# A change to a kernel

A Trainium2 kernel in raw Bass for eight cores. Each change is traced through the code before it is run; then its result is given, and at the end why.

## The inputs

From the reference program:

~~~python
kernel_name = 'mk_cond_seq_d1_seqx_r2_6d04ed'
~~~

The reference program's inputs, by name, type and shape, before any split over the cores:

~~~text
x: float32 [16, 512, 512]
cond_1024: float32 [16, 512]
L0_cond_ln1_w: float32 [512]
L0_cond_ln1_b: float32 [512]
L0_cond_ln2_w: float32 [512]
L0_cond_ln2_b: float32 [512]
L0_cond_wq: float32 [512, 512]
L0_cond_bq: float32 [512]
L0_cond_wk: float32 [512, 512]
L0_cond_bk: float32 [512]
L0_cond_wv: float32 [512, 512]
L0_cond_bv: float32 [512]
L0_cond_wo: float32 [512, 512]
L0_cond_bo: float32 [512]
L0_cond_wt_attn: float32 [512, 1024]
L0_cond_bt_attn: float32 [1024]
L0_cond_wt_ffn: float32 [512, 1024]
L0_cond_bt_ffn: float32 [1024]
L0_cond_w1: float32 [512, 2048]
L0_cond_b1: float32 [2048]
L0_cond_w2: float32 [2048, 512]
L0_cond_b2: float32 [512]
~~~

## The kernel

This version passes the check below. Parts that the changes do not touch are left out, as marked.

~~~python
from contextlib import ExitStack
import concourse.bass as bass
from concourse import mybir
ALU = mybir.AluOpType
ACT = mybir.ActivationFunctionType
AX = mybir.AxisListType
F32 = mybir.dt.float32
F32R = mybir.dt.float32r
P = 128
HI, LO = 0, 1
PASSES = [(HI, HI), (HI, LO), (LO, HI)]
Q_LO, Q_HI, K_HI, K_LO = range(4)
STACK_PARTS = [slice(Q_HI, K_HI + 1), slice(Q_LO, K_HI + 1, 2), slice(Q_HI, K_LO + 1, 2)]
EPS = 1e-5
DMA = 16
VECS = ("ln1_w", "ln1_b", "ln2_w", "ln2_b", "bq", "bk", "bv", "bt_attn", "bt_ffn", "b1")
def r(ap):
    return ap.bitcast(F32R)
def wait(eng, sem, value):
    if value > 0:
        eng.wait_ge(sem, value)
def conditioned_layer(nc, x, condT_in, vecs, wq, wk, wv, wo, bo, wt_attn, wt_ffn, w1, w2, b2, out):
    NB, T, D = x.shape
    KF = w1.shape[0]
    HD = 32
    NH = D // HD
    TT = T // P
    KD = D // P
    HG = P // HD
    NG = NH // HG
    RING = 8
    SUB = 4
    VW = 2 * HD + 1
    HALF = D // 2
# ... lines 35 to 43 left out
    def at(name, shape, offset):
        return nc.alloc_sbuf_tensor_at(name, shape, F32, offset=offset)
# ... lines 46 to 50 left out
    def sb(name, shape):
        n = 4
        for s in shape[1:]:
            n *= s
        return at(name, shape, take(n))
# ... lines 56 to 61 stand in the diff
    minus_half = sb("minus_half", [P, TT])
    stats = sb("stats", [P, TT, 6])
    mean_var = sb("mean_var", [P, TT, 2])
    neg_mean = sb("neg_mean", [P, TT])
    var_eps = sb("var_eps", [P, TT])
    rstd = sb("rstd", [P, TT])
    xz = sb("xz", [P, TT, D])
    xt = sb("xt", [P, T])
# ... lines 70 to 75 stand in the diff
    W_BYTES, FRING, RAW = 2 * KD * D * 4, 5, 4
    AHEAD = 3
    assert FRING == AHEAD + 2
    qkv_place = take(3 * W_BYTES)
    w_at = {n: at(f"w_{n}", [P, 2, KD, D], qkv_place + i * W_BYTES) for i, n in enumerate("kqv")}
    w_at["o"] = w_o
    w1_ring = at("w1_ring", [P, FRING, 2, KD, P], qkv_place)
    w2_ring = at("w2_ring", [P, FRING, 2, D], qkv_place + FRING * 2 * D * 4)
    raw = at("raw", [P, RAW, D], qkv_place + 2 * FRING * 2 * D * 4)
    assert 2 * FRING * 2 * D * 4 + RAW * D * 4 <= 3 * W_BYTES
    TILE = T * 4
    p_place, pf_place, halves_place, attnT_place = take(8 * TILE), take(4 * TILE), take(4 * TILE), take(8 * TILE)
    p_hi = at("p_hi", [P, 4, T], p_place)
    p_lo = at("p_lo", [P, 4, T], p_place + 4 * TILE)
    p_full = at("p_full", [P, 4, T], pf_place)
# ... lines 91 to 106 stand in the diff
    head_ones = sb("head_ones", [P, P])
# ... lines 108 to 113 stand in the diff
    zrows = staging
    lnT, fnT = [attnT, xnT], [xnT, attnT]
    hid, hid_full = p_hi, p_full
    with ExitStack() as whole:
        def sem(name):
            return whole.enter_context(nc.semaphore(name))
        st_pair, s_pair = (whole.enter_context(nc.psum_tensor(f"{name}_pair", [P, 2, 512], F32)) for name in ("st", "s"))
        ps = [pair[:, e, :] for pair in (st_pair, s_pair) for e in range(2)]
# ... lines 122 to 133 stand in the diff
        moments_done, rstd_done, z_done = sem("moments_done"), sem("rstd_done"), sem("z_done")
        x_turned, xt_copied, xn_hi, xn_lo = sem("x_turned"), sem("xt_copied"), sem("xn_hi"), sem("xn_lo")
        qk_ready, qk_hi, qk_lo = sem("qk_ready"), sem("qk_hi"), sem("qk_lo")
        stack_landed = [sem(f"stack_landed{i}") for i in range(RING)]
        v_ready, v_hi, v_lo = sem("v_ready"), sem("v_hi"), sem("v_lo")
        o_ready = sem("o_ready")
        s_ready, max_done = sem("s_ready"), sem("max_done")
        neg_turned, neg_copied = sem("neg_turned"), sem("neg_copied")
        neg_landed = [sem(f"neg_landed{i}") for i in range(2)]
        st_ready, exp_done, av_done = sem("st_ready"), sem("exp_done"), sem("av_done")
        split_dve, split_pool = sem("split_dve"), sem("split_pool")
        u_copied, halves_added, normed = sem("u_copied"), sem("halves_added"), sem("normed")
        halves_landed = [sem(f"halves_landed{i}") for i in range(2)]
        sum_landed = [sem(f"sum_landed{i}") for i in range(2)]
        recip_full, recip_hi, recip_done = sem("recip_full"), sem("recip_hi"), sem("recip_done")
        recip_row_landed, recip_spread = sem("recip_row_landed"), sem("recip_spread")
        head_ones_step = sem("head_ones_step")
        attn_hi, attn_lo = sem("attn_hi"), sem("attn_lo")
        resid_landed, resid_ready, res_done = sem("resid_landed"), sem("resid_ready"), sem("res_done")
        fstats_done, fmv_done, fmoments_done = sem("fstats_done"), sem("fmv_done"), sem("fmoments_done")
        frstd_done, fz_done, f_turned = sem("frstd_done"), sem("fz_done"), sem("f_turned")
        ft_copied, fn_hi, fn_lo, b2_added = sem("ft_copied"), sem("fn_hi"), sem("fn_lo"), sem("b2_added")
        fw_landed = [sem(f"fw_landed{i}") for i in range(RAW)]
# ... lines 157 to 164 stand in the diff
                 ("k", 0, 3, whole_slot(3)), ("q", 0, 3, whole_slot(4)), ("v", 0, 3, whole_slot(5)),
                 ("o", -1, 0, [24, 25, 27]), ("o", -1, 1, [28, 30, 31]), ("o", -1, 2, [33, 34, 36]),
                 ("o", -1, 3, [37, 38, 40]), ("k", 1, 0, whole_slot(9)), ("q", 1, 0, whole_slot(10)),
# ... lines 168 to 174 stand in the diff
                return SPREAD[i]
            return FIRST.get((kind, n), slots) if b == -1 else slots
# ... lines 177 to 183 stand in the diff
                return 18
            return unit_slots(b, i)[-1] + 1
        TURNS = sorted([(36 if t == 8 else SUB * t + 1, "neg", (t + 2) // NH, (t + 2) % NH // 2) for t in range(0, NH, 2)]
                       + [(23, "x", 1, 0), (27, "x", 1, 1), (30, "x", 1, 2), (34, "x", 1, 3)]
                       + [(50, "f", -1, 0), (51, "f", -1, 1), (53, "f", -1, 2), (54, "f", -1, 3)]
                       + [(32, "recip", 0, 0), (46, "recip", 0, 1), (62, "recip", 0, 2), (14, "recip", -1, 3)])
        ATTN_AT = [{37: (0, 0), 51: (0, 1)}, {3: (-1, 2), 18: (-1, 3), 47: (0, 0), 54: (0, 1)}]
# ... lines 191 to 202 stand in the diff
        FW_SPLIT_AT = {52: 0, 57: 2, 58: 1, 60: 3, 62: 4}
        FIRST_ORDER = [0, 2, 1, 3, 4, 5]
# ... lines 205 to 208 left out
        O_STEP = {4 + n: n for n in range(TT)}
        RES_STEP = {5 + n: n for n in range(TT)}
# ... lines 211 to 220 stand in the diff
        RESID_AT = {4: 0, 6: 1, 8: 2, 10: 3}
        MOMENTS2_AT, ROWS2_AT = 44, [47, 47, 48, 48]
        UNMAXED = NH * NB - 4
        def halves_for(bb, g):
# ... lines 225 to 230 stand in the diff
            return n % SUB in POOL_KT[n // 64]
        def tile_split(eng, n):
# ... lines 233 to 239 left out
        def bank_freed(b, i):
            freed = {"k": qk_lo, "q": qk_lo, "v": v_lo, "o": res_done}
# ... lines 242 to 286 left out
        def out_projection(pe, bank, n, part):
            for m in range(4 * part, 4 * part + 4):
                g, j = m // 3, m % 3
                a, c = PASSES[j]
                last = pe.matmul(bank[:], r(attnT[:, a, g, n * P:(n + 1) * P]), r(w_o[:, c, g, :]),
# ... lines 292 to 301 left out
        with nc.Block() as block:
            @block.tensor
            def _(pe):
# ... lines 305 to 320 stand in the diff
                    if part == 0:
# ... lines 322 to 325 left out
                    if kind in "qk":
                        if kind == "k" and n == 0:
                            wait(pe, xn_lo, KD * bb + part + 1)
                        for j, (a, c) in enumerate(PASSES):
                            last = pe.matmul(bank[:], r(w_at[kind][:, a, part, n * P:(n + 1) * P]),
# ... lines 331 to 334 left out
                    elif kind == "v":
                        half, tile = n // 2, 2 * (n % 2) + part // 2
                        o = bank[:, (part // 2) * HALF:(part // 2 + 1) * HALF]
                        for k in (2 * (part % 2), 2 * (part % 2) + 1):
                            for j, (a, c) in enumerate(PASSES):
                                last = pe.matmul(o, r(lnT[bb][:, a, k, tile * P:(tile + 1) * P]),
                                                 r(w_at["v"][:, c, k, half * HALF:(half + 1) * HALF]),
                                                 start=(k == 0 and j == 0), stop=(k == KD - 1 and j == 2))
                        if part == 3:
                            last.then_inc(v_ready, 1)
                    else:
                        if n == 0 and part == 0:
                            wait(pe, attn_lo, NG * (bb + 1))
                        last = out_projection(pe, bank, n, part)
                        if part == 2:
                            last.then_inc(o_ready, 1)
                def attend(b, live, tau):
                    rel, h, kt = lagging(tau, 3)
                    if rel in live:
# ... lines 354 to 360 stand in the diff
                            if last_heads:
# ... lines 362 to 368 left out
                def up(i, parts=range(KD)):
# ... lines 370 to 377 left out
                    for k in parts:
                        if c == 0:
                            wait(pe, fn_lo, KD * b + k + 1)
                        for j, (a, d) in enumerate(PASSES):
                            last = pe.matmul(HB[i % 2][:], r(w1_ring[:, i % FRING, a, k, :]), r(fnT[b][:, d, k, :]),
# ... lines 383 to 389 left out
                def one_pass(b, live):
# ... lines 391 to 393 left out
                    for tau in range(64):
# ... lines 395 to 403 left out
                        if rel in live and tau % 2 == 0:
# ... lines 405 to 407 left out
                            for e in range(2):
                                pe.matmul(S[e][:], r(stack[0:96, 0, h % RING, (s + e) * P:(s + e + 1) * P]),
                                          r(stack[0:96, 1, h % RING, :]), start=True, stop=True).then_inc(s_ready, 1)
                        if s == 2:
                            attend(b, live, tau)
                        for i, (_, rel, _, _) in enumerate(UNITS):
                            for part, slot in enumerate(unit_slots(b, i)):
                                if slot == tau and rel in live:
                                    project(b, i, part)
                        for i, (when, kind, rel, n) in enumerate(TURNS):
                            if when != tau or rel not in live or (kind == "x" and b == -1):
                                continue
# ... lines 420 to 431 stand in the diff
                                bank = f_bank(n) if kind == "f" else TR
                                if bank is TR:
# ... lines 434 to 436 left out
                                    wait(pe, ft_copied, n - 1)
# ... lines 438 to 448 stand in the diff
                            up(*UP_AT[tau])
# ... lines 450 to 468 stand in the diff
                    wait(pe, hid_lo, i + 1)
# ... lines 470 to 474 left out
                    for q in range(TT):
                        if c == 0 and b:
                            wait(pe, acc_read, TT * (b - 1) + q + 1)
                        for j, (a, d) in enumerate(PASSES):
                            last = pe.matmul(ACC[q][:], r(hid[:, 2 * (i % 2) + a, q * P:(q + 1) * P]),
# ... lines 480 to 485 left out
                for i in range(STEPS + 1):
# ... lines 487 to 498 left out
                    if i in O_STEP:
# ... lines 500 to 504 left out
                        for part in range(3):
                            last = out_projection(pe, TB[n % 2], n, part)
                        last.then_inc(o_ready, 1)
                    if i in TURN_STEP:
# ... lines 509 to 513 left out
                        for q in range(TT):
                            last = pe.transpose(TB[f % 2][:, q * P:(q + 1) * P], zrows[:, q, f * P:(f + 1) * P], ident[:])
                        last.then_inc(f_turned, 1)
            @block.scalar
            def _(act):
                def round_weight(n, h):
                    hi, _, words = w_piece(n, h)
                    act.wait_ge(w_landed[n, h], DMA)
                    act.activation(r(hi), words, ACT.Copy).then_inc(w_hi_done, 1)
                def round_fw(j):
                    hi, _, words = fw_piece(j)
# ... lines 525 to 528 left out
                        downs(act, j // 2 - FRING + 1)
# ... lines 530 to 540 stand in the diff
                    if kind in "qk":
# ... lines 542 to 550 stand in the diff
                        wait(act, av_done, 64 * bb - 32 if n < 2 else 64 * bb)
                        k, h = 2 * (n % 2), 8 * (n // 2)
                        act.activation(r(v_op[:, k:k + 2, h:h + 8, 0:HD]),
                                       bank[:].rearrange("p (k h e) -> p k h e", k=2, h=8), ACT.Copy).then_inc(v_hi, 1)
                def copy_u(bb, h):
                    wait(act, av_done, 64 * bb + SUB * h + 4)
                    wait(act, halves_landed[h % 2], 2 * DMA * (8 * bb + h // 2))
                    wait(act, sum_landed[h % 2], DMA * (8 * bb + h // 2))
                    act.activation(u_sb[:, h % 2, :], u_bank(NH * bb + h)[0:VW, :], ACT.Copy).then_inc(u_copied, 1)
                def attention_hi(bb, g):
# ... lines 561 to 565 left out
                    act.activation(r(attnT[:, HI, g, :]), halves_for(bb, g)[:, 0, :], ACT.Identity,
                                   bias=vec[:, col["bv"] + g:col["bv"] + g + 1]).then_inc(attn_hi, 1)
                def modulate_second(b, f, bank):
                    wait(act, f_turned, KD * b + f + 1)
                    wait(act, st_ready, 64 * NB - 16)
                    act.activation(f_mod[:, f, :], bank[:], ACT.Identity, bias=mod[:, 1, 1, f, b:b + 1],
                                   scale=mod[:, 1, 0, f, b:b + 1]).then_inc(ft_copied, 1)
                def one_pass(b, live):
                    if b == 0:
                        act.wait_ge(w_lo_done, len(W_PIECES))
                    for tau in range(64):
                        t, s = tau // SUB, tau % SUB
                        for when, kind, rel, n in TURNS:
# ... lines 579 to 585 left out
                            elif kind == "x" and b >= 0:
                                wait(act, x_turned, KD * bb + n + 1)
                                wait(act, xn_lo, KD * bb + n)
                                act.activation(xt[:], TR[:], ACT.Identity, bias=mod[:, 0, 1, n, bb:bb + 1],
                                               scale=mod[:, 0, 0, n, bb:bb + 1]).then_inc(xt_copied, 1)
                        for when, kind, rel, f in TURNS:
                            if kind == "f" and when + F_LAG == tau and rel in live:
                                if f == 0:
                                    act.wait_ge(mod_done, 2)
                                modulate_second(b + rel, f, f_bank(f))
                        if 0 in live:
# ... lines 597 to 599 left out
                            act.activation(r(p_hi[:, tau % 4, :]), ST[tau % 2][:], ACT.Exp, scale=SCALE)
# ... lines 601 to 603 left out
                                copy_u(b + rel, h)
# ... lines 605 to 612 stand in the diff
                            if evacuated_at(b, i) == tau and rel in live and kind != "o":
# ... lines 614 to 617 left out
                def modulate_first(f):
# ... lines 619 to 629 stand in the diff
                modulate_first(2)
                modulate_first(3)
                passes(one_pass)
                for i in range(STEPS):
# ... lines 634 to 637 left out
                    if i < 2:
                        tile_split(act, 64 * NB - SUB + i)
                    act.activation(hid_full[:, i % 2, :], HB[i % 2][:], ACT.Gelu,
                                   bias=vec[:, col["b1"] + i % KF:col["b1"] + i % KF + 1]).then_inc(gelu_done, 1)
# ... lines 642 to 645 left out
                    if i + AHEAD < STEPS:
                        round_fw(2 * (i + AHEAD))
# ... lines 648 to 669 stand in the diff
                    dve.tensor_tensor(r(lo), words, hi, ALU.subtract).then_inc(fw_lo, 1)
                def split_first_fw(j):
                    hi, lo, words = fw_piece(j)
                    dve.wait_ge(fw_landed[j % RAW], DMA * (j // RAW + 1))
                    dve.tensor_copy(r(hi), words).then_inc(fw_hi_first, 1)
                    dve.wait_ge(fw_hi_first, FIRST_ORDER.index(j) + 1)
                    dve.tensor_tensor(r(lo), words, hi, ALU.subtract).then_inc(fw_lo_first, 1)
                def split_turned(hi_done, lo_done, to, b, f, tile):
                    dve.tensor_copy(r(to[:, HI, f, :]), tile[:]).then_inc(hi_done, 1)
                    wait(dve, hi_done, KD * b + f + 1)
                    dve.tensor_tensor(r(to[:, LO, f, :]), tile[:], to[:, HI, f, :], ALU.subtract).then_inc(lo_done, 1)
# ... lines 681 to 693 left out
                def evacuate(b, i):
                    kind, rel, n, _ = UNITS[i]
                    bank, bb = G[i % 2], b + rel
# ... lines 697 to 704 stand in the diff
                        dve.tensor_tensor(r(v_op[:, k:k + 2, h:h + 8, HD:2 * HD]),
                                          bank[:].rearrange("p (k h e) -> p k h e", k=2, h=8),
                                          v_op[:, k:k + 2, h:h + 8, 0:HD], ALU.subtract).then_inc(v_lo, 1)
                    else:
                        residual(bb, n, bank)
                def split_probabilities(b, live, tau):
                    rel, h, kt = lagging(tau, 1)
                    n = 64 * (b + rel) + SUB * h + kt
                    if rel in live and not splits_on_pool(n):
                        wait(dve, exp_done, n + 1)
                        dve.tensor_tensor(r(p_lo[:, kt, :]), p_full[:, kt, :], p_hi[:, kt, :],
                                          ALU.subtract).then_inc(split_dve, 1)
# ... lines 717 to 736 left out
                def one_pass(b, live):
                    for tau in range(64):
# ... lines 739 to 766 left out
                        for when, kind, rel, f in TURNS:
# ... lines 768 to 775 left out
                            elif kind == "f" and tau == when + F_LAG + 1:
# ... lines 777 to 780 left out
                                split_turned(fn_hi, fn_lo, fnT[bb], bb, f, f_mod[:, f, :])
# ... lines 782 to 785 left out
                            reciprocals(b + rel, g)
# ... lines 787 to 794 stand in the diff
                            if i == 0:
                                dve.wait_ge(frstd_done, 1)
                                for h in range(NH - HG, NH):
                                    wait(dve, stack_landed[h % RING], 3 * DMA * 2 * NB)
                            dve.tensor_scalar(zrows[:, i, :], res[0][:, i, :], neg_mean[:, i:i + 1], rstd[:, i:i + 1],
                                              ALU.add, ALU.mult).then_inc(fz_done, 1)
# ... lines 801 to 808 left out
                for i in range(TT):
# ... lines 810 to 819 stand in the diff
                        split_probabilities(NB, {-1}, 0)
                    if i in DONE_STEP:
                        b = DONE_STEP[i]
                        for q in range(TT):
                            wait(dve, acc_ready, TT * b + q + 1)
                            wait(dve, b2_added, TT * b + q + 1)
                            dve.tensor_tensor(res[b][:, q, :], ACC[q][:], res[b][:, q, :], ALU.add).then_inc(acc_read, 1)
# ... lines 827 to 858 left out
            def _(pool):
# ... lines 860 to 868 left out
                def normal_rows(i, rows_in, rows_out, z):
                    pool.tensor_scalar(rows_out[:, i, :], rows_in[:, i, :], neg_mean[:, i:i + 1], rstd[:, i:i + 1],
                                       ALU.add, ALU.mult).then_inc(z, 1)
                def second_rows(bb, i):
                    if i == 0:
                        for h in range(NH - HG, NH):
                            wait(pool, stack_landed[h % RING], 3 * DMA * 2 * NB)
                        wait(pool, f_turned, KD * bb)
                    normal_rows(i, res[bb], zrows, fz_done)
# ... lines 878 to 884 stand in the diff
                    pool.tensor_tensor(res[bb][:, i, :], res[bb][:, i, :], b2_b[:], ALU.add).then_inc(b2_added, 1)
                def split_probabilities(b, live, tau):
                    rel, h, kt = lagging(tau, 1)
                    n = 64 * (b + rel) + SUB * h + kt
                    if rel in live and splits_on_pool(n):
                        wait(pool, exp_done, n + 1)
                        pool.tensor_tensor(r(p_lo[:, kt, :]), p_full[:, kt, :], p_hi[:, kt, :],
                                           ALU.subtract).then_inc(split_pool, 1)
                def split_weight(n, h):
                    hi, lo, words = w_piece(n, h)
                    pool.wait_ge(w_hi_done, W_PIECES.index((n, h)) + 1)
                    pool.tensor_tensor(r(lo), words, hi, ALU.subtract).then_inc(w_lo_done, 1)
                def add_halves(bb, g):
                    for i in range(2):
# ... lines 899 to 904 stand in the diff
                                   pattern=[[-1, P]], channel_multiplier=1).then_inc(ident_done, 1)
                pool.memset(head_ones_raw[:], 0.0).then_inc(head_ones_step, 1)
                for part in range(2):
                    pool.wait_ge(head_ones_step, part + 1)
                    pool.affine_select(out=head_ones_raw[:], in_=head_ones_raw[:], compare_op=ALU.not_equal,
                                       fill=1.0, base=-ROW - HG * part, pattern=[[-1, HG], [0, HD]],
# ... lines 911 to 948 left out
            def _(sp):
                def heads_out(bb, h):
                    j, g = h % HG, h // HG
                    wait(sp, u_copied, NH * bb + h + 1)
                    wait(sp, recip_done, NG * bb + g)
                    sp.dma_start(sums[16 * j:16 * j + 16, :], u_sb[2 * HD:VW, h % 2, :]).then_inc(sum_landed[h % 2], DMA)
                    if j == 0 and (bb, g) == (NB - 1, 2):
                        wait(sp, qk_ready, 2 * KD * NB)
                        wait(sp, v_ready, 4 * NB)
                    elif j == 0:
                        wait(sp, attn_lo, NG * bb + g - 1)
# ... lines 960 to 969 stand in the diff
                    for part in range(2):
                        sp.dma_start(rows[ROW + HG * part:ROW + HG * (part + 1), 1, :],
                                     recips[:, 1 + part, :]).then_inc(recip_row_landed, DMA)
                def load_fw(j):
                    i, c = j // 2, j // 2 % KF
                    if j >= RAW:
                        fw_split(sp, j - RAW)
                    words = raw[:, j % RAW, :]
                    if j % 2 == 0:
                        sp.dma_start(words.rearrange("p (k n) -> p k n", k=KD), w1[c]).then_inc(fw_landed[j % RAW], DMA)
# ... lines 980 to 985 left out
                def one_pass(b, live):
                    for tau in range(64):
# ... lines 988 to 994 left out
                        for when, kind, rel, n in TURNS:
                            if kind == "neg" and when + 2 == tau and rel in live:
                                bb = b + rel
                                wait(sp, neg_copied, 8 * bb + n + 1)
                                h = 2 * n % RING
                                sp.dma_start(stack[96:97, 0, h:h + 2, :].rearrange("a h t -> a (h t)"), rows[ROW:ROW + 2 * TT, 0, n % 2 * P:(n % 2 + 1) * P]
                                             ).then_inc(neg_landed[n % 2], DMA)
                        for rel, h in STACK_AT[b].get(tau, ()):
                            if rel not in live:
                                continue
                            bb, g, j = b + rel, h // HG, h % HG
                            wait(sp, qk_lo, 2 * KD * bb + 2 * g + 2)
# ... lines 1007 to 1013 stand in the diff
                                heads_out(b + rel, h)
                        if tau - 1 in RECIP_AT and RECIP_AT[tau - 1][0] in live:
                            recip_rows(b + RECIP_AT[tau - 1][0], RECIP_AT[tau - 1][1])
                        if b == NB - 1 and tau in FW_LOAD_AT:
                            if FW_LOAD_AT[tau] == 0:
                                wait(sp, qk_ready, 2 * KD * NB)
                                wait(sp, v_ready, 4 * NB)
                            load_fw(FW_LOAD_AT[tau])
# ... lines 1022 to 1040 stand in the diff
                        load_fw(RAW + 3)
                        heads_out(NB - 1, NH - 2)
# ... lines 1043 to 1048 left out
                    if i == 4:
                        wait(sp, attn_lo, NG * NB)
                        sp.dma_start(res[1], x_v[1]).then_inc(resid_landed, DMA)
# ... lines 1052 to 1062 left out
def kernel(**inputs):
# ... lines 1064 to 1067 left out
    D = x.shape[2]
# ... lines 1069 to 1080 left out
    for core in range(CORES):
# ... lines 1082 to 1088 left out
~~~

## The check

Each version is built for the chip and then run in the instruction-level simulator with its race detector on. The run must end, and the outputs must be finite and agree with the reference within bounds. A version can fail by a data race, a semaphore race, a deadlock, NaN or inf, wrong values, a read of memory that it has not written, or a refusal by the build. The simulator fills memory that was never written with NaN and refuses most reads of bytes that still belong to an earlier tile.

## Change 1, to the kernel above

~~~diff
--- before.py
+++ after.py
@@ -56,6 +56,7 @@
     ident = sb("ident", [P, P])
     vec = sb("vec", [P, n_vec])
     condT = sb("condT", [P, KD, NB])
+    t_sum = sb("t_sum", [P, 2, 2, KD, NB])
     one_plus = sb("one_plus", [P, 2, KD, NB])
     shift_part = sb("shift_part", [P, 2, 2, KD, NB])
     mod = sb("mod", [P, 2, 2, KD, NB])
@@ -70,6 +71,7 @@
     xnT_place = take(2 * KD * T * 4)
     xnT = at("xnT", [P, 2, KD, T], xnT_place)
     staging = sb("staging", [P, 4, T])
+    ones_row = sb("ones_row", [1, P])
     bo_b = sb("bo_b", [P, D])
     b2_b = sb("b2_b", [P, D])
     w_o = sb("w_o", [P, 2, KD, D])
@@ -91,16 +93,16 @@
     u_place = take(2 * TILE)
     u_sb = at("u_sb", [VW, 2, T], u_place)
     rows = at("rows", [P, 2, T], u_place)
+    bias_rows = at("bias_rows", [1, 2, D], u_place)
     ROW = 96
     halves = at("halves", [P, 2, 2, T], halves_place)
     third_halves = at("third_halves", [P, 2, T], qkv_place + (FRING - 1) * 2 * D * 4)
     attnT = at("attnT", [P, 2, NG, T], attnT_place)
     wt_raw = [[at(f"wt_raw_attn{h}", [P, KD, D], p_place + h * 4 * TILE) for h in range(2)],
-              [at(f"wt_raw_ffn{h}", [P, KD, D], xnT_place + h * 4 * TILE) for h in range(2)]]
+              [at(f"wt_raw_ffn{h}", [P, KD, D], xnT_place + (1 - h) * 4 * TILE) for h in range(2)]]
     w_raw = {"k": at("w_raw_k", [P, 2, KD, HALF], pf_place), "q": at("w_raw_q", [P, 2, KD, HALF], halves_place),
-             "v": at("w_raw_v", [P, 2, KD, HALF], p_place), "o": at("w_raw_o", [P, 2, KD, HALF], p_place + 4 * TILE)}
-    recip_b = sb("recip_b", [P, T])
-    t_rows = [[at(f"t_rows_attn{h}", [NB, D], attnT_place + h * TILE) for h in range(2)], [xt, recip_b]]
+             "v": at("w_raw_v", [P, 2, KD, HALF], xnT_place), "o": at("w_raw_o", [P, 2, KD, HALF], p_place + 4 * TILE)}
+    staging_second = at("staging_second", [P, 4, T], xnT_place + 4 * TILE)
     sums = sb("sums", [HG * 16, T // 16])
     recips = sb("recips", [HG * 16, 3, T // 16])
     head_ones_raw = sb("head_ones_raw", [P, P])
@@ -108,6 +110,7 @@
     neg_max = sb("neg_max", [P, 2, 2, TT])
     stack_place = take(2 * RING * T * 4)
     stack = at("stack", [P, 2, RING, T], stack_place)
+    xt_second = at("xt_second", [P, T], stack_place)
     f_mod = at("f_mod", [P, KD, T], stack_place)
     v_op = sb("v_op", [P, TT, NH, VW])
     res = [xz, halves[:].rearrange("p g c t -> p (g c) t")]
@@ -122,12 +125,13 @@
         ps += [whole.enter_context(nc.psum_tensor(f"ps{i}", [P, 512], F32)) for i in range(4, 8)]
         ST, S, G, TR, U = ps[0:2], ps[2:4], ps[4:6], ps[6], ps[7]
         ACC, HB, TB = ps[0:4], ps[4:6], ps[6:8]
-        vec_landed, cond_landed, bias_landed = sem("vec_landed"), sem("cond_landed"), sem("bias_landed")
+        vec_landed, cond_landed, bias_landed = sem("vec_landed"), sem("cond_landed"), [sem(f"bias_landed{i}") for i in range(2)]
+        row_ones_done, bias_spread, bias_copied = sem("row_ones_done"), sem("bias_spread"), sem("bias_copied")
         wt_landed = [[[sem(f"wt_landed{i}_{h}_{k}") for k in range(0, KD, 2)] for h in range(2)] for i in range(2)]
         w_landed = {(n, h): sem(f"w_landed_{n}{h}") for n in "kqvo" for h in range(2)}
         x0_landed = [sem(f"x0_landed{i}") for i in range(2)]
         ident_zero, ident_done, half_done, ones_done = sem("ident_zero"), sem("ident_done"), sem("half_done"), sem("ones_done")
-        t_ready, t_copied, t_turned = sem("t_ready"), sem("t_copied"), sem("t_turned")
+        t_ready, t_summed = sem("t_ready"), sem("t_summed")
         mod_step, mod_done = sem("mod_step"), sem("mod_done")
         w_hi_done, w_lo_done = sem("w_hi_done"), sem("w_lo_done")
         x_landed, stats_done, mv_done = sem("x_landed"), sem("stats_done"), sem("mv_done")
@@ -157,8 +161,8 @@
         fw_hi_first, fw_lo_first, fw_hi, fw_lo = sem("fw_hi_first"), sem("fw_lo_first"), sem("fw_hi"), sem("fw_lo")
         h_ready, gelu_done, hid_hi, hid_lo = sem("h_ready"), sem("gelu_done"), sem("hid_hi"), sem("hid_lo")
         down_done, acc_ready, acc_read, out_stored = sem("down_done"), sem("acc_ready"), sem("acc_read"), sem("out_stored")
-        W_PIECES = [("k", 0), ("q", 0), ("v", 0), ("k", 1), ("q", 1), ("v", 1), ("o", 0), ("o", 1)]
-        W_SPLIT_AT = {36: ("v", 0), 41: ("k", 1), 45: ("q", 1), 47: ("v", 1), 48: ("o", 0), 49: ("o", 1)}
+        W_PIECES = [("k", 0), ("q", 0), ("v", 0), ("k", 1), ("v", 1), ("q", 1), ("o", 0), ("o", 1)]
+        W_SPLIT_AT = {36: ("v", 0), 41: ("k", 1), 45: ("v", 1), 49: ("q", 1), 51: ("o", 0), 54: ("o", 1)}
         def whole_slot(t):
             return [SUB * t + s for s in range(SUB)]
         UNITS = [("k", 0, 2, whole_slot(0)), ("q", 0, 2, whole_slot(1)), ("v", 0, 2, whole_slot(2)),
@@ -168,7 +172,7 @@
                  ("v", 1, 0, whole_slot(11)), ("k", 1, 1, whole_slot(12)), ("q", 1, 1, whole_slot(13)),
                  ("v", 1, 1, [55, 57, 59, 60])]
         SPREAD = [[0, 1, 3, 4], [5, 6, 8, 9], [11, 12, 14, 15], [16, 17, 18, 19], [20, 22, 23, 24], [26, 28, 30, 31]]
-        FIRST = {("v", 0): [44, 44, 45, 45], ("k", 1): [46] * SUB, ("q", 1): [47] * SUB, ("v", 1): [56, 57, 59, 61]}
+        FIRST = {("v", 0): [44, 44, 45, 45], ("k", 1): [46] * SUB, ("q", 1): [47] * SUB, ("v", 1): [49, 50, 51, 52]}
         def unit_slots(b, i):
             kind, _, n, slots = UNITS[i]
             if b == 0 and i < len(SPREAD):
@@ -177,7 +181,7 @@
         def evacuated_at(b, i):
             kind, rel, n, _ = UNITS[i]
             if b == -1 and n == 1 and kind in "kq":
-                return 54 + (kind == "q")
+                return 47 + (kind == "q")
             if (kind, rel, n) == ("k", 1, 1):
                 return 53
             if (kind, rel, n) == ("k", 0, 3) and b:
@@ -191,12 +195,12 @@
         RECIP_AT = {23: (0, 0), 39: (0, 1), 55: (0, 2), 7: (-1, 3)}
         STACK_LATE = {45: [(1, 0)], 47: [(1, 1)], 48: [(1, 2)], 49: [(1, 3)], 57: [(1, 4)], 58: [(1, 5)], 60: [(1, 6)]}
         STACK_AT = {-1: {45: [(1, 0)], 47: [(1, 1)], 48: [(1, 2)], 49: [(1, 3)],
-                         56: [(1, 4)], 60: [(1, 5)], 61: [(1, 6)], 62: [(1, 7)]},
+                         52: [(1, 4)], 56: [(1, 5)], 60: [(1, 6)], 62: [(1, 7)]},
                     0: STACK_LATE | {12: [(0, 8)], 13: [(0, 9)], 14: [(0, 10)], 16: [(0, 11)],
                                      26: [(0, 12)], 27: [(0, 13)], 29: [(0, 14)], 32: [(0, 15)]},
                     1: {0: [(0, 7)], 10: [(0, 8)], 11: [(0, 9)], 13: [(0, 10)], 16: [(0, 11)],
                         26: [(0, 12)], 27: [(0, 13)], 29: [(0, 14)], 32: [(0, 15)]}}
-        WARM_UP = 15
+        WARM_UP = 28
         STEPS = NB * KF
         FIRST_PIECES = 2 * AHEAD
         FW_LOAD_AT = {40: 0, 41: 1, 42: 2, 43: 3, 53: 4, 60: 5, 61: 6}
@@ -211,10 +215,10 @@
         STATS_STEP = {6 + n: n for n in range(TT)}
         TURN_STEP = {10 + f: f for f in range(KD)}
         DONE_STEP = {KF + 1: 0, STEPS: 1}
-        CONDITION_AT = {slot: (1 - i // KD, i % KD) for i, slot in enumerate((49, 51, 52, 54, 55, 57, 58, 60))}
-        T_COPY_AT, T_TURN_AT, MODULATION_AT = {55: 1, 61: 0}, {62: 1, 63: 0}, 63
-        T_BANKS = [[ps[4], ps[5]], [ps[0], ps[1]]]
-        MOD_BANK = [[ps[7][:, 0:KD * NB], ps[6][:, 0:KD * NB]], [ps[7][:, h * KD * NB:(h + 1) * KD * NB] for h in range(2)]]
+        WT_LOAD_AT = {1: 1, 5: 0}
+        CONDITION_AT = {11: (1, [0]), 12: (1, [1]), 13: (1, [2]), 14: (1, [3]), 19: (0, [0, 1]), 20: (0, [2, 3])}
+        SCALE_AT, SHIFT_AT = 15, 21
+        MOD_BANK = [[ps[7], ps[6]], [ps[6], ps[6]]]
         POOL_KT = [(3,), (1, 3)]
         ADD_HALVES_AT = {27: (0, 0), 43: (0, 1), 59: (0, 2), 11: (-1, 3)}
         MOMENTS_AT, ROWS_AT = 15, {16: 0, 17: 1, 19: 2, 20: 3}
@@ -225,6 +229,8 @@
             return third_halves if (bb, g) == (NB - 1, 2) else halves[:, g % 2]
         def f_bank(f):
             return TR if f % 2 == 0 else G[1]
+        def staging_for(bb, g):
+            return staging_second if (bb, g) == (0, 1) else staging
         def u_bank(head):
             return S[0] if head >= UNMAXED and head % 2 == 0 else U
         def splits_on_pool(n):
@@ -305,16 +311,11 @@
                 def condition(i, h, k):
                     if k % 2 == 0:
                         pe.wait_ge(wt_landed[i][h][k // 2], DMA)
-                    last = pe.matmul(T_BANKS[i][h][0:NB, :], condT[:, k, :], wt_raw[i][h][:, k, :],
-                                     start=(k == 0), stop=(k == KD - 1))
+                    for f in range(KD):
+                        last = pe.matmul(MOD_BANK[i][h][:, (k * KD + f) * NB:(k * KD + f + 1) * NB],
+                                         wt_raw[i][h][:, k, f * P:(f + 1) * P], condT[:, k, :], start=True, stop=True)
                     if k == KD - 1:
                         last.then_inc(t_ready, 1)
-                def turn_condition(i, h):
-                    pe.wait_ge(t_copied, 2 * i + 2 - h)
-                    for k in range(KD):
-                        last = pe.transpose(MOD_BANK[i][h][:, k * NB:(k + 1) * NB], t_rows[i][h][0:NB, k * P:(k + 1) * P],
-                                            ident[0:NB, 0:NB])
-                    last.then_inc(t_turned, 1)
                 def project(b, i, part):
                     kind, rel, n, subs = UNITS[i]
                     bank, bb = G[i % 2], b + rel
@@ -354,7 +355,7 @@
                         n = 64 * (b + rel) + SUB * h + kt
                         tile_split(pe, n)
                         if n == 0:
-                            wait(pe, mod_done, 2)
+                            wait(pe, mod_done, 1)
                         if kt == 0:
                             last_heads = NH * (b + rel) + h >= UNMAXED
                             wait(pe, u_copied, NH * (b + rel) + h - last_heads)
@@ -420,12 +421,18 @@
                             if kind == "neg":
                                 wait(pe, max_done, 32 * (b + rel) + 4 * n + 4)
                                 wait(pe, *turn_bank_freed(b, i))
+                                if b == 0 and when > min(CONDITION_AT):
+                                    pe.wait_ge(t_summed, 3)
+                                if b == 0 and when > max(CONDITION_AT):
+                                    pe.wait_ge(t_summed, 4)
                                 pe.transpose(TR[0:2 * TT, 0:P], neg_max[:, n % 2].rearrange("p h q -> p (h q)"),
                                              ident[:]).then_inc(neg_turned, 1)
                             elif kind == "recip":
                                 wait(pe, *turn_bank_freed(b, i))
                                 spread_recips(b + rel, n)
                             else:
+                                if kind == "x" and b == 0 and n == 0:
+                                    pe.wait_ge(t_summed, 4)
                                 rows_done, rows_of, turned = ((z_done, xz, x_turned) if kind == "x"
                                                               else (fz_done, zrows, f_turned))
                                 wait(pe, rows_done, TT * (b + rel + 1))
@@ -438,11 +445,12 @@
                                 for q in range(TT):
                                     last = pe.transpose(bank[:, q * P:(q + 1) * P], rows_of[:, q, n * P:(n + 1) * P], ident[:])
                                 last.then_inc(turned, 1)
-                        if b == -1 and tau in CONDITION_AT:
-                            h, k = CONDITION_AT[tau]
-                            condition(1, h, k)
-                        if b == -1 and tau in T_TURN_AT:
-                            turn_condition(1, T_TURN_AT[tau])
+                        if b == 0 and tau in CONDITION_AT:
+                            h, ks = CONDITION_AT[tau]
+                            if ks[0] == 0:
+                                pe.wait_ge(neg_copied, 4 - h)
+                            for k in ks:
+                                condition(1, h, k)
                         if s != 2:
                             attend(b, live, tau)
                         if b == NB - 1 and tau in UP_AT:
@@ -450,19 +458,22 @@
                 pe.wait_ge(ident_done, 1)
                 for _ in range(WARM_UP):
                     pe.matmul(ps[7][:, 0:P], ident[:], ident[:], start=True, stop=True)
+                pe.wait_ge(row_ones_done, 1)
+                for i in range(2):
+                    pe.wait_ge(bias_landed[i], DMA)
+                    pe.matmul(ps[2 + i][:], ones_row[0:1, :], bias_rows[0:1, i, :], start=True, stop=True).then_inc(bias_spread, 1)
                 pe.wait_ge(cond_landed, DMA)
-                for h in (1, 0):
-                    for k in range(KD):
-                        condition(0, h, k)
-                        if (h, k) == (0, 0):
-                            turn_condition(0, 1)
+                for k in range(KD):
+                    condition(0, 1, k)
                 pe.wait_ge(z_done, TT)
                 for f in range(KD):
+                    if f >= 2:
+                        pe.wait_ge(bias_copied, f - 1)
                     for q in range(TT):
                         last = pe.transpose(ps[f][:, q * P:(q + 1) * P], xz[:, q, f * P:(f + 1) * P], ident[:])
                     last.then_inc(x_turned, 1)
-                    if f == 0:
-                        turn_condition(0, 0)
+                for k in range(KD):
+                    condition(0, 0, k)
                 passes(one_pass)
                 def down(i):
                     b, c = i // KF, i % KF
@@ -530,11 +541,6 @@
                     if j == 2 * (FRING - 1):
                         wait(act, attn_lo, NG + 3)
                     act.activation(r(hi), words, ACT.Copy).then_inc(fw_hi, 1)
-                def copy_condition(i, h):
-                    act.wait_ge(t_ready, 2 * i + 2 - h)
-                    if i:
-                        act.wait_ge(xn_lo, KD)
-                    act.activation(t_rows[i][h][0:NB, :], T_BANKS[i][h][0:NB, :], ACT.Copy).then_inc(t_copied, 1)
                 def evacuate(b, i):
                     kind, rel, n, _ = UNITS[i]
                     bank, bb = G[i % 2], b + rel
@@ -542,9 +548,12 @@
                         wait(act, qk_ready, unit_index(kind, bb, n) + 1)
                         if kind == "k":
                             for j in range(HG):
-                                wait(act, stack_landed[(n + 1) % 2 * HG + j], 3 * DMA * (2 * bb + (n + 1) // 2))
+                                if (bb, n) == (0, 2):
+                                    wait(act, stack_landed[j], 3 * DMA)
+                                if (bb, n) != (0, 1):
+                                    wait(act, stack_landed[(n + 1) % 2 * HG + j], 3 * DMA * (2 * bb + (n + 1) // 2))
                         part, bias = (K_HI, col["bk"]) if kind == "k" else (Q_HI, col["bq"])
-                        act.activation(r(staging[:, part, :]), bank[:], ACT.Identity,
+                        act.activation(r(staging_for(bb, n)[:, part, :]), bank[:], ACT.Identity,
                                        bias=vec[:, bias + n:bias + n + 1]).then_inc(qk_hi, 1)
                     elif kind == "v":
                         wait(act, v_ready, 4 * bb + n + 1)
@@ -605,8 +614,6 @@
                         if 0 in live:
                             act.activation(p_full[:, tau % 4, :], ST[tau % 2][:], ACT.Exp,
                                            scale=SCALE).then_inc(exp_done, 1)
-                        if b == -1 and tau in T_COPY_AT:
-                            copy_condition(1, T_COPY_AT[tau])
                         if b == -1 and tau in W_SPLIT_AT:
                             round_weight(*W_SPLIT_AT[tau])
                         for i, (kind, rel, _, _) in enumerate(UNITS):
@@ -619,11 +626,12 @@
                     act.wait_ge(x_turned, f + 1)
                     act.wait_ge(mod_done, 1)
                     wait(act, xn_lo, f - 1)
-                    act.activation((xt, recip_b)[f % 2][:], ps[f][:], ACT.Identity, bias=mod[:, 0, 1, f, 0:1],
+                    act.activation((xt, xt_second)[f % 2][:], ps[f][:], ACT.Identity, bias=mod[:, 0, 1, f, 0:1],
                                    scale=mod[:, 0, 0, f, 0:1]).then_inc(xt_copied, 1)
-                copy_condition(0, 1)
+                for i, bias_b in enumerate((bo_b, b2_b)):
+                    act.wait_ge(bias_spread, i + 1)
+                    act.activation(bias_b[:], ps[2 + i][:], ACT.Copy).then_inc(bias_copied, 1)
                 round_weight("k", 0)
-                copy_condition(0, 0)
                 round_weight("q", 0)
                 modulate_first(0)
                 modulate_first(1)
@@ -648,22 +656,29 @@
                         round_fw(2 * (i + AHEAD) + 1)
             @block.vector
             def _(dve):
-                def modulation(i):
+                def modulation(i, parts):
                     w, b, t = col["ln%d_w" % (i + 1)], col["ln%d_b" % (i + 1)], col[("bt_attn", "bt_ffn")[i]]
                     def over_batch(c):
                         return vec[:, c:c + KD].unsqueeze(2).broadcast_to([P, KD, NB])
-                    shift_ps, scale_ps = (part.rearrange("p (f b) -> p f b", f=KD) for part in MOD_BANK[i])
-                    dve.wait_ge(t_turned, 2 * i + 1 + i)
-                    dve.scalar_tensor_tensor(one_plus[:, i], scale_ps, 1.0, over_batch(t + KD), ALU.add, ALU.add
-                                             ).then_inc(mod_step, 1)
-                    dve.wait_ge(mod_step, 4 * i + 1)
-                    dve.tensor_tensor(mod[:, i, 0], one_plus[:, i], over_batch(w), ALU.mult).then_inc(mod_step, 1)
-                    dve.tensor_tensor(shift_part[:, i, 0], one_plus[:, i], over_batch(b), ALU.mult).then_inc(mod_step, 1)
-                    dve.wait_ge(mod_step, 4 * i + 3)
-                    dve.tensor_tensor(shift_part[:, i, 1], shift_part[:, i, 0], over_batch(t), ALU.add).then_inc(mod_step, 1)
-                    dve.wait_ge(mod_step, 4 * i + 4)
-                    dve.wait_ge(t_turned, 2 * i + 2)
-                    dve.tensor_tensor(mod[:, i, 1], shift_part[:, i, 1], shift_ps, ALU.add).then_inc(mod_done, 1)
+                    def summed(h):
+                        parts_of = MOD_BANK[i][h][:, 0:KD * KD * NB].rearrange("p (k f b) -> p f b k", k=KD, f=KD)
+                        dve.wait_ge(t_ready, 2 * i + 2 - h)
+                        dve.tensor_reduce(t_sum[:, i, h], parts_of, AX.X, ALU.add).then_inc(t_summed, 1)
+                        dve.wait_ge(t_summed, 2 * i + 2 - h)
+                        return t_sum[:, i, h]
+                    if "scale" in parts:
+                        scale_sum = summed(1)
+                        dve.scalar_tensor_tensor(one_plus[:, i], scale_sum, 1.0, over_batch(t + KD), ALU.add, ALU.add
+                                                 ).then_inc(mod_step, 1)
+                        dve.wait_ge(mod_step, 4 * i + 1)
+                        dve.tensor_tensor(mod[:, i, 0], one_plus[:, i], over_batch(w), ALU.mult).then_inc(mod_step, 1)
+                        dve.tensor_tensor(shift_part[:, i, 0], one_plus[:, i], over_batch(b), ALU.mult).then_inc(mod_step, 1)
+                        dve.wait_ge(mod_step, 4 * i + 3)
+                        dve.tensor_tensor(shift_part[:, i, 1], shift_part[:, i, 0], over_batch(t), ALU.add).then_inc(mod_step, 1)
+                    if "shift" in parts:
+                        shift_sum = summed(0)
+                        dve.wait_ge(mod_step, 4 * i + 4)
+                        dve.tensor_tensor(mod[:, i, 1], shift_part[:, i, 1], shift_sum, ALU.add).then_inc(mod_done, 1)
                 def split_fw(j):
                     hi, lo, words = fw_piece(j)
                     dve.wait_ge(fw_hi, j + 1 - FIRST_PIECES)
@@ -697,8 +712,9 @@
                     if kind in "qk":
                         wait(dve, qk_hi, unit_index(kind, bb, n) + 1)
                         hi, lo, bias = (K_HI, K_LO, col["bk"]) if kind == "k" else (Q_HI, Q_LO, col["bq"])
-                        dve.scalar_tensor_tensor(r(staging[:, lo, :]), bank[:], vec[:, bias + n:bias + n + 1],
-                                                 staging[:, hi, :], ALU.add, ALU.subtract).then_inc(qk_lo, 1)
+                        to = staging_for(bb, n)
+                        dve.scalar_tensor_tensor(r(to[:, lo, :]), bank[:], vec[:, bias + n:bias + n + 1],
+                                                 to[:, hi, :], ALU.add, ALU.subtract).then_inc(qk_lo, 1)
                     elif kind == "v":
                         wait(dve, v_hi, 4 * bb + n + 1)
                         k, h = 2 * (n % 2), 8 * (n // 2)
@@ -787,8 +803,10 @@
                         if b >= 0 and tau - 1 in ATTN_AT[b]:
                             rel, g = ATTN_AT[b][tau - 1]
                             attention_lo(b + rel, g)
-                        if b == -1 and tau == MODULATION_AT:
-                            modulation(1)
+                        if b == 0 and tau == SCALE_AT:
+                            modulation(1, ("scale",))
+                        if b == 0 and tau == SHIFT_AT:
+                            modulation(1, ("shift",))
                         for i, slot in enumerate(ROWS2_AT):
                             if b != NB - 1 or slot != tau:
                                 continue
@@ -810,10 +828,10 @@
                     dve.tensor_scalar(xz[:, i, :], xz[:, i, :], neg_mean[:, i:i + 1], rstd[:, i:i + 1],
                                       ALU.add, ALU.mult).then_inc(z_done, 1)
                 dve.wait_ge(vec_landed, DMA)
-                modulation(0)
+                modulation(0, ("scale", "shift"))
                 for f in range(KD):
                     dve.wait_ge(xt_copied, f + 1)
-                    split_turned(xn_hi, xn_lo, lnT[0], 0, f, (xt, recip_b)[f % 2])
+                    split_turned(xn_hi, xn_lo, lnT[0], 0, f, (xt, xt_second)[f % 2])
                 passes(one_pass)
                 for i in range(STEPS + 1):
                     if i == 0:
@@ -878,7 +896,7 @@
                 def residual_bias(bb, i):
                     if i == 0:
                         pool.wait_ge(resid_landed, DMA * (bb + 1))
-                        pool.wait_ge(bias_landed, 2 * DMA)
+                        pool.wait_ge(bias_copied, 2)
                     pool.tensor_tensor(res[bb][:, i, :], res[bb][:, i, :], bo_b[:], ALU.add).then_inc(resid_ready, 1)
                 def add_b2(bb, i):
                     wait(pool, fz_done, TT * bb + i + 1)
@@ -899,6 +917,7 @@
                         wait(pool, halves_landed[i], 2 * DMA * (8 * bb + 2 * g + 2))
                     a = halves_for(bb, g)[:, 0, :]
                     pool.tensor_tensor(a, a, halves_for(bb, g)[:, 1, :], ALU.add).then_inc(halves_added, 1)
+                pool.memset(ones_row[:], 1.0).then_inc(row_ones_done, 1)
                 pool.memset(ident[:], 0.0).then_inc(ident_zero, 1)
                 pool.wait_ge(ident_zero, 1)
                 pool.affine_select(out=ident[:], in_=ident[:], compare_op=ALU.not_equal, fill=1.0, base=0,
@@ -960,10 +979,11 @@
                     for c in range(2):
                         sp.dma_start(halves_for(bb, g)[HD * j:HD * (j + 1), c, :],
                                      u_sb[HD * c:HD * (c + 1), h % 2, :]).then_inc(halves_landed[h % 2], DMA)
-                def load_condition(i, weight):
-                    for h in (1, 0):
-                        for k in range(0, KD, 2):
-                            sp.dma_start(wt_raw[i][h][:, k:k + 2], weight[h, :, k:k + 2]).then_inc(wt_landed[i][h][k // 2], DMA)
+                def load_condition(i, weight, h):
+                    for k in range(0, KD, 2):
+                        sp.dma_start(wt_raw[i][h][:, k:k + 2], weight[h, :, k:k + 2]).then_inc(wt_landed[i][h][k // 2], DMA)
+                def load_weight(n, h):
+                    sp.dma_start(w_raw[n][:, h], W_IN[n][h]).then_inc(w_landed[n, h], DMA)
                 def recip_rows(bb, g):
                     wait(sp, recip_done, NG * bb + g + 1)
                     wait(sp, recip_spread, NG * bb + g)
@@ -1007,7 +1027,14 @@
                             wait(sp, st_ready, 64 * bb + SUB * (h - RING) + 4)
                             for i, parts in enumerate(STACK_PARTS):
                                 sp.dma_start(stack[HD * i:HD * (i + 1), :, h % RING, :],
-                                             staging[HD * j:HD * (j + 1), parts, :]).then_inc(stack_landed[h % RING], DMA)
+                                             staging_for(bb, g)[HD * j:HD * (j + 1), parts, :]).then_inc(stack_landed[h % RING], DMA)
+                        if b == 0 and tau in WT_LOAD_AT:
+                            if WT_LOAD_AT[tau]:
+                                wait(sp, w_lo_done, W_PIECES.index(("v", 1)) + 1)
+                            else:
+                                for h in range(HG, 2 * HG):
+                                    wait(sp, stack_landed[h], 3 * DMA)
+                            load_condition(1, wt_ffn, WT_LOAD_AT[tau])
                         if s == 0:
                             rel, h = (0, t - 2) if t >= 2 else (-1, t + NH - 2)
                             if rel in live:
@@ -1022,19 +1049,18 @@
                 sp.dma_start(condT[:], condT_in).then_inc(cond_landed, DMA)
                 for i in range(2):
                     sp.dma_start(xz[:, 2 * i:2 * i + 2, :], x_v[0, :, 2 * i:2 * i + 2, :]).then_inc(x0_landed[i], DMA)
-                load_condition(0, wt_attn)
+                W_IN = {"k": wk, "q": wq, "v": wv, "o": wo}
+                load_condition(0, wt_attn, 1)
+                for i, bias in enumerate((bo, b2)):
+                    sp.dma_start(bias_rows[0:1, i, :], bias.rearrange("(a d) -> a d", a=1)).then_inc(bias_landed[i], DMA)
+                load_weight("k", 0)
+                load_weight("q", 0)
                 sp.dma_start(vec[:], vecs).then_inc(vec_landed, DMA)
-                W_IN = {"k": wk, "q": wq, "v": wv, "o": wo}
-                for n, h in (("k", 0), ("q", 0), ("k", 1), ("q", 1)):
-                    sp.dma_start(w_raw[n][:, h], W_IN[n][h]).then_inc(w_landed[n, h], DMA)
-                sp.wait_ge(t_ready, 2)
-                for n, h in W_PIECES:
-                    if n in "kq":
-                        continue
-                    sp.dma_start(w_raw[n][:, h], W_IN[n][h]).then_inc(w_landed[n, h], DMA)
-                sp.dma_start(bo_b[:], bo.rearrange("(a d) -> a d", a=1).partition_broadcast(P)).then_inc(bias_landed, DMA)
-                sp.dma_start(b2_b[:], b2.rearrange("(a d) -> a d", a=1).partition_broadcast(P)).then_inc(bias_landed, DMA)
-                load_condition(1, wt_ffn)
+                load_condition(0, wt_attn, 0)
+                for n, h in W_PIECES[2:]:
+                    if n == "o" and h == 0:
+                        sp.wait_ge(t_ready, 1)
+                    load_weight(n, h)
                 passes(one_pass)
                 for i in range(STEPS):
                     if i == 0:
~~~

### Trace

1. Hunks in order.
- Tensors: `t_sum`, `ones_row` added; `bias_rows` at `u_place`; `wt_raw_ffn` halves swapped; `w_raw_v` moved to `xnT_place`; `staging_second` in the upper half of `xnT`; `xt_second` on `stack_place`; `recip_b` and `t_rows` removed.
- Semaphores: `bias_landed` split in two; `row_ones_done`, `bias_spread`, `bias_copied`, `t_summed` added; `t_copied`, `t_turned` removed.
- Tables: `W_PIECES`, `W_SPLIT_AT`, `FIRST`, evacuation slots, `STACK_AT[-1]`, `WARM_UP`, `WT_LOAD_AT`, `CONDITION_AT`, `SCALE_AT`, `SHIFT_AT`, `MOD_BANK`.
- PE: `condition` writes 2-column partials; `mod_done` wait drops from 2 to 1; `t_summed` waits; bias matmuls; prologue reordered.
- ACT: bias copies, staging waits. DVE: reduction over partials, split `modulation`. Pool: ones row, `bias_copied`. SP: loads reordered and ffn loads moved into pass 0.

2. Space. `t_sum` is 2·2·4·2·4 = 128 bytes and `ones_row` is 512; `recip_b` gave 2048 back. The total shrinks.

3. Is `condition` still the same sum? For each k and f, one matmul with K = 128, M = 128, N = 2 writes columns (4k+f)·2 onward. Partials cover columns 0 to 31. Each has `start=True`. The Trainium skill's PSUM page says this clears bits over the bank but not data, and nothing accumulates, so earlier partials survive. The reduction reads `"p (k f b) -> p f b k"` and sums X = k, giving `[P, 4, 2]`, the shape of `t_sum[:, i, h]`. VectorE may read PSUM, and the output is SBUF fp32. Correct.

4. Counts. `t_ready` goes 1 (attn, h=1), 2 (attn, h=0), 3, 4; DVE waits for `2*i+2-h` = 1, 2, 3, 4. `t_summed` matches and also guards the DVE read of `t_sum`. `mod_step` rises by four per i; waits at 4i+1, 4i+3, 4i+4 match, the last of them in the "shift" part. Closed.

5. Prologue banks. Warm-up writes ps[7]; biases use ps[2], ps[3]; attn scale uses ps[6]; turned x uses ps[0..3]; attn shift uses ps[7]. For f=2 PE waits `bias_copied` 1, for f=3 it waits 2, so ACT has left both banks. The first attention write to U = ps[7] waits `mod_done` 1, which follows the reduction of ps[7]. The first write to TR = ps[6] is the `neg` turn at tau 57 of pass -1. It waits `max_done` 4, incremented by DVE after modulation(0) in its own queue, whose reduction it had itself waited for. Closed.

6. Prologue cycle? PE needs `row_ones_done` (Pool's first instruction), the bias DMAs, then `wt_landed[0][1]`, which SP issues without waiting. Next PE needs `z_done`, which DVE issues before modulation(0). ACT copies the biases before `round_weight`, so f=2, 3 proceed. Then condition(0,0) gives `t_ready` 2, DVE gives `mod_done` 1, ACT modulates. SP waits `t_ready` 1 only before o's first half, after loading v0, k1, v1, q1. No cycle.

7. TR in pass 0. `neg` turns are at tau 1 (n=1), 9 (n=2), 17 (n=3), 25 (n=4); n=0 was turned in pass -1. `condition(1,1,·)` at 11 to 14 waits `neg_copied` 3, i.e. n=0, 1, 2. The turn at 17 is above 11 and waits `t_summed` 3. `condition(1,0,·)` at 19, 20 waits `neg_copied` 4, i.e. n=3. The x turn at 23 and the neg turn at 25 wait `t_summed` 4. Could the recip turn at 14 fall between? Its rel is -1, which names batch -1 in pass 0; the first recip for batch 0 is at 32. So every sharer of the bank is ordered. DVE sums at 15 and 21, after PE's 14 and 20 and before PE needs them, and neither sum depends on PE work past the waits. No deadlock.

8. `xnT` region. TILE = 2048 for T = 512, and `xnT` is 8 tiles. `w_raw_v` is 2·4·256·4 = 8192 bytes, tiles 0 to 3; `staging_second` is tiles 4 to 7. ffn h=1 lands on tiles 0 to 3 after `w_lo_done` 5; the new list has ("v",1) at index 4, so both v pieces have been read by ACT and Pool. ffn h=0 lands on tiles 4 to 7 after `stack_landed[4..7]` reach 48, i.e. all three DMAs of heads 4 to 7, the only readers of `staging_second`. DVE fills `xnT` for batch 1 only after the x turns, and those wait `t_summed` 4. Closed.

9. `staging` reuse. Group 1 of batch 0 no longer needs staging to be free. k of group 2 waits `stack_landed[0..3]` ≥ 48 (heads 0 to 3 copied out) and also slots 4 to 7 ≥ 48. Group 3 waits slots 0 to 3 at 96, heads 8 to 11. Batch 1 group 0 waits slots 4 to 7 at 96. Both the ACT hi and the DVE lo use `staging_for`, and the SP read uses it too. SP's head 4 at tau 52 waits `qk_lo` 4, reached after evacuations at 47 and 48. Closed.

10. G banks in pass -1. v0 is unit 12 (G[0]), k1 unit 13 (G[1]) at 46, q1 unit 14 (G[0]) at 47 after v0's evacuation at 46, v1 unit 15 (G[1]) at 49 after k1's at 47. The body of `bank_freed` is partly left out, but the order of slots needs nothing from later slots. Groups 0 and 1 use column half 0, whose pieces are split at 36 or earlier. Piece order agrees: 36 v0, 41 k1, 45 v1, 49 q1, 51 o0, 54 o1.

11. `wt_raw_attn` aliases. h=1 lies under `w_raw_o`, loaded after `t_ready` 1. h=0 lies under `p_hi`, whose first exp follows `st_ready`, issued by PE after condition(0,0); matmuls complete in order. `p_lo` over `w_raw_o` is guarded by ACT's wait for `w_lo_done` = 8 before pass 0. Closed.

12. `xt_second` lies on `stack[:, 0, 0, :]`. Head 0's stack DMA waits `qk_lo` 2, behind projections that wait for all four `xn_lo`, so both uses are over. The ones of the stack belong to index 1 of dim 1 and are not covered. f=3 reuses it after `xn_lo` 2, i.e. f=1 split.

13. `bias_rows` sits on partition 0 at `u_place`. The printed writers of `rows` use partitions from 96, and `u_sb` is first written in pass 0, long after PE read the biases. Whether a left-out line fills `rows` or names `recip_b` does not show. K = 1 fp32 with a row of 1.0 reproduces each bias. Pool waits `bias_copied` 2 before `bo_b`, and `b2_b` is covered by the same wait.

14. Weighing. No fault follows from the printed lines. The riskiest access is the sharing of TR between neg turns and ffn partials, closed by `pe.wait_ge(t_summed, 3)` with `neg_copied, 4 - h`; next is the ffn load over `staging_second`, closed by `stack_landed[h], 3 * DMA`. The remaining doubt lies in left-out lines. The forecast is a pass.

Verdict before the run: it passes the check (chance of passing: 82 in 100).

### Result

The version passed the check. It also gave the right result on a Trainium2 chip.

## Why change 1 passed

A near version failed with a data race:

~~~text
PsumBankConflict: PSUM bank conflict (core 0): PE WRITE(ps6) and the earlier Activation READ(ps6) both use PSUM bank 6, partitions 0-31, and nothing orders them: the earlier instruction is Activation instruction #45 and engine PE is only synchronized with Activation instructions through #44.
Prior Instruction I-2860 : ACT Activation out=[dt.float32r@rows_74_set+98304:[[1024, 8], [1, 128]]] in=[dt.float32@ps6_set:[[512, 8], [1, 128]], 0, 1, 0] func=ActivationFunctionType.Copy  update:S[neg_copied]++1
[cut]
~~~

From that version to this one:

~~~diff
--- before.py
+++ after.py
@@ -449,5 +449,5 @@
                             h, ks = CONDITION_AT[tau]
                             if ks[0] == 0:
-                                pe.wait_ge(neg_copied, 3 - h + (h == 0))
+                                pe.wait_ge(neg_copied, 4 - h)
                             for k in ks:
                                 condition(1, h, k)
~~~

The tightest place is bank `ps[6]` in pass 0. It is `TR` for the neg turns, and `MOD_BANK[1]` puts both ffn partial sums there too. The turn for n=0 is at slot 57 of pass -1; those for n=1 and n=2 are at slots 1 and 9 of pass 0. Three turns therefore precede slot 11, and ACT copies each out with an increment of `neg_copied`. `pe.wait_ge(neg_copied, 4 - h)` gives 3 for h=1, exactly those three. For h=0 it gives 4, adding the turn at 17.

The near version's `3 - h + (h == 0)` gives 2 for h=1 and still 4 for h=0. PE could then write partials while ACT was reading the turn at 9. The message fits: PE WRITE(ps6) against an Activation read of ps6 that updates `neg_copied`, with PE synchronized one Activation instruction short, #44 and not #45. The message does not name the turn, but its output offset 98304 is 96 · 1024, row `ROW` with no column offset. SP reads the copies at `n % 2 * P`, so n is even, and n=0 is already covered by a wait for 2; the read is the n=2 copy.

The deciding rule, that two engines may not use one bank and quadrant unordered, is in the message and in the Trainium skill's PSUM page. In the other direction, `t_summed` 3 and 4 hold later turns until DVE has reduced the partials.

The trace in hindsight. The forecast was right. Step 7 decided it, counting `neg_copied` to 3 and 4 against the turns at 1, 9, 17 and 25. One detail of step 8 is false: the stack DMAs are not the only readers of `staging_second`, because DVE's `scalar_tensor_tensor` also reads `to[:, hi, :]`. The step's conclusion stands, since those DMAs wait for `qk_lo`, which that instruction increments. Recounted: `w_lo_done` 5 covers both v pieces, `stack_landed` 48 is three DMAs of 16, and group 3 waits for 96. Step 5 rested on left-out lines for the DVE increments of `max_done`, step 10 for `bank_freed` and the piece layout, and step 13 for `rows` and `recip_b`. The pass settles that nothing left out breaks the check; the chip run gave the right result too.

To carry over. When new matmul output is put into a PSUM bank that another engine still drains, count every drain issued before the new write, including one started in the previous pass, and compare that count with the wait's constant for each value of its index.
